# A change to a kernel

A Trainium2 kernel in raw Bass. Each change is traced through the code before it is run; then its result is given, and at the end why.

## The inputs

From the reference program:

~~~python
kernel_name = 'mk_adaln_d1_jaxref_r8_9d657c'
~~~

The reference program's inputs, by name, type and shape:

~~~text
L0_attn_x: float32 [16, 256, 256]
L0_attn_wq_codes: float32 [256, 2048]
L0_attn_wq_scales: float32 [8, 2048]
L0_attn_bq: float32 [2048]
L0_attn_wk_codes: float32 [256, 2048]
L0_attn_wk_scales: float32 [8, 2048]
L0_attn_bk: float32 [2048]
L0_attn_wv_codes: float32 [256, 2048]
L0_attn_wv_scales: float32 [8, 2048]
L0_attn_bv: float32 [2048]
L0_attn_wo_codes: float32 [2048, 256]
L0_attn_wo_scales: float32 [64, 256]
L0_attn_bo: float32 [256]
L0_ffn_W_fc: float32 [1024, 256]
L0_ffn_W_proj: float32 [256, 1024]
L0_c: float32 [16, 256]
L0_wmod: float32 [256, 1536]
~~~

## The kernel

This version passes the check below. Parts that the changes do not touch are left out, as marked.

~~~python
from contextlib import ExitStack
import numpy as np
import concourse.bass as bass
from concourse import mybir
F32 = mybir.dt.float32
F32R = mybir.dt.float32r
BF16 = mybir.dt.bfloat16
ALU = mybir.AluOpType
ACT = mybir.ActivationFunctionType
AX = mybir.AxisListType
P = 128
SA, CA1, GA, SB, CB1, GB, GABO = range(7)
NMOD = 7
def build_adaln_block(nc, x, wq_codes, wq_scales, bq, wk_codes, wk_scales, bk, wv_codes, wv_scales, bv,
                      wo_codes, wo_scales, bo, w_fc, w_proj, c, wmod, out):
    B, S, D = x.shape
    FEAT = wq_codes.shape[1]
    HD = 128
    H = FEAT // HD
    HID = w_fc.shape[0]
    BLOCK = D // wq_scales.shape[0]
    GROUP = 64
    DC = D // P
    NB = 2
    PAIRS = B // NB
    T = NB * S
    TC = T // P
    QC = S // P
    HC = HID // P
# ... lines 30 to 38 stand in the diff
        top = [base]
        def at(name, shape, dt, offset):
            return nc.alloc_sbuf_tensor_at(name, shape, dt, offset=offset)
        def room(nbytes):
            offset = top[0]
# ... lines 44 to 46 left out
        def own(name, shape, dt):
            return at(name, shape, dt, room(int(np.prod(shape[1:])) * (2 if dt == BF16 else 4)))
# ... lines 49 to 52 left out
        att0 = top[0]
# ... lines 54 to 57 left out
        pT0 = top[0]
        pT = [[own(f"pT_{p}{s}", [P, T], F32R) for s in range(NB)] for p in ("hi", "lo")]
# ... lines 60 to 62 left out
        x_in = at("x_in", [P, TC, D], F32, xin_at)
        vecT = at("vecT", [P, DC, T], F32, xin_at)
        relu = [at(f"relu{b}", [P, T], F32, xin_at + b * T * 4) for b in range(2)]
        ffn0 = top[0]
        x_res = own("x_res", [P, TC, D], F32)
# ... lines 68 to 75 stand in the diff
        neg_half = own("neg_half", [P, TC], F32)
        bqs = own("bqs", [P, H], F32)
        bks = own("bks", [P, H], F32)
        bvs = own("bvs", [P, H], F32)
        bos = own("bos", [P, DC], F32)
        mod = own("mod", [P, PAIRS, NMOD * DC, NB], F32)
        mod_ln1 = own("mod_ln1", [P, NMOD * DC, NB], F32)
        mod_y = own("mod_y", [P, NMOD * DC, NB], F32)
        neg_max = own("neg_max", [P, NB, QC], F32)
        row_sum = own("row_sum", [P, NB, QC], F32)
        row_inv = own("row_inv", [P, NB, QC], F32)
        stats = [own(f"stats{k}", [P, TC, 6], F32) for k in range(2)]
# ... lines 88 to 112 stand in the diff
        a_ps, b_ps = bank("a_ps"), bank("b_ps")
        s_ps = [bank(f"s_ps{s}") for s in range(NB)]
        t_ps = bank("t_ps")
        o_ps = bank("o_ps")
        fc_dram = nc.dram_tensor("fc_dram", (HC, P, DC * P), F32, kind="Internal").ap()
# ... lines 118 to 130 stand in the diff
        q_hi = sem("q_hi"); q_lo = sem("q_lo"); k_hi = sem("k_hi"); k_lo = sem("k_lo")
        v_hi = sem("v_hi"); v_lo = sem("v_lo")
        scores_ready = sem("scores_ready"); max_ready = sem("max_ready"); exp_done = sem("exp_done")
        inv_ready = sem("inv_ready"); norm_done = sem("norm_done")
# ... lines 135 to 141 left out
        xn_ready = [sem(f"xn_ready{k}") for k in range(2)]
        lnT_ready = [sem(f"lnT_ready{k}") for k in range(2)]
        ln_hi = [sem(f"ln_hi{k}") for k in range(2)]
        ln_f32 = [sem(f"ln_f32{k}") for k in range(2)]
# ... lines 146 to 152 stand in the diff
        zT_act = sem("zT_act"); zT_dve = sem("zT_dve"); ztr_ready = sem("ztr_ready")
        out_ready = sem("out_ready"); out_stored = sem("out_stored")
        x_pairs = x.rearrange("(p s) (c t) d -> p t (s c) d", s=NB, t=P)
        out_pairs = out.rearrange("(p s) (c t) d -> p t (s c) d", s=NB, t=P)
        def wait(eng, semaphore, value):
            if isinstance(value, int) and value <= 0:
# ... lines 159 to 167 stand in the diff
            return mats[m][2][part][:, d, c0:c0 + WB]
        def staged(t, m):
            return t[:, :].rearrange("p (h n) -> p h n", n=D) if m == "o" else t[:, :]
        block = ctx.enter_context(nc.Block())
        @block.sync
        def _(sp):
# ... lines 174 to 191 stand in the diff
                    sp.dma_start(staged(w_stage[b], m),
                                 wo_codes.rearrange("(h p) n -> p h n", p=P)[:, c0:c0 + HB, :]).then_inc(w_in[b], 16)
                    for g in range(P // BLOCK):
                        src = wo_scales.rearrange("(h g) n -> g h n", g=P // BLOCK)[g:g + 1, c0:c0 + HB, :]
                        sp.dma_start(staged(s_stage[b], m)[g * BLOCK:(g + 1) * BLOCK],
                                     src.to_broadcast([BLOCK, HB, D])).then_inc(w_in[b], 16)
                else:
                    codes, scales, _ = mats[m]
                    sp.dma_start(w_stage[b][:, :], codes[d * P:(d + 1) * P, c0:c0 + WB]).then_inc(w_in[b], 16)
                    for g in range(P // BLOCK):
# ... lines 202 to 207 stand in the diff
                sp.wait_ge(ln_lo[0], DC * p)
# ... lines 209 to 224 stand in the diff
                load_ffn(i)
                store(i)
# ... lines 227 to 230 left out
        def _(pool):
# ... lines 232 to 237 left out
            def product(j):
                m, d, c0 = blocks[j]
                pool.wait_ge(w_in[j % NST], 16 * (1 + P // BLOCK) * (j // NST + 1))
                pool.tensor_tensor(w_stage[j % NST][:, :], w_stage[j % NST][:, :], s_stage[j % NST][:, :],
                                   ALU.mult).then_inc(w_prod, 1)
# ... lines 243 to 258 stand in the diff
                    pool.wait_ge(inv_ready, NB * (N0 + h) + s + 1)
                    pool.tensor_tensor(prob[s][:, :, :], prob[s][:, :, :],
                                       row_inv[:, s, :].unsqueeze(2).to_broadcast([P, QC, S]),
                                       ALU.mult).then_inc(norm_done, 1)
            def ffn(p):
                for n in range(1, HC):
                    pool.wait_ge(h4_done, HC * p + n + 1)
                    if n >= 2:
                        pool.wait_ge(sum_done, (HC - 1) * p + n - 1)
                    pool.tensor_tensor(sq_sum[:, :], sq_sum[:, :], relu[n % 2][:, :],
# ... lines 269 to 275 stand in the diff
                        ffn(i)
                    slot(H * i, h)
# ... lines 278 to 281 left out
            for h in range(CUT, H):
                slot(H * (PAIRS - 1), h)
            rstd_of(1, PAIRS)
# ... lines 285 to 307 stand in the diff
                    act.activation(dst[0][:, d, :], vecT[:, d, :], ACT.Copy).then_inc(ln_hi[k], 1)
            def ln1_T(p):
                wait(act, v_ready, H * p)
                wait(act, k_ready, H * p)
                ln_T(0, p, hT)
# ... lines 313 to 335 left out
            def softmax_exp(N0, h, s):
                act.wait_ge(max_ready, NB * (N0 + h) + s + 1)
                wait(act, pT_ready, NB * (N0 + h - 1) + s + 1)
                for q in range(QC):
# ... lines 340 to 346 stand in the diff
                    split_o(N0, h - 2)
                if first:
                    first()
                if h >= 1:
# ... lines 351 to 362 stand in the diff
                act.wait_ge(ln_lo[0], DC * ln1_count)
                for s in range(NB):
                    act.activation(vecT[:, 0, s * S:(s + 1) * S], y_ps[0][:, s * S:(s + 1) * S], ACT.Identity,
                                   scale=mod_y[:, GA * DC, s:s + 1],
                                   bias=mod_y[:, GABO * DC, s:s + 1]).then_inc(yT_act, 1)
            def ffn(p):
                for n in range(HC):
# ... lines 370 to 378 left out
                    act.activation(pT[0][n % 2][:, :], sq[n % 2][:, :], ACT.Copy).then_inc(r_hi, 1)
                    act.activation((relu[n % 2] if n else sq_sum)[:, :], sq[n % 2][:, :], ACT.Square).then_inc(h4_done, 1)
                act.wait_ge(f2_done, HC * (p + 1))
                act.wait_ge(sum_done, (HC - 1) * (p + 1))
# ... lines 383 to 401 stand in the diff
                         first=(lambda: ffn(i)) if h == H + 4 else None,
                         second=(lambda: ln1_T(i + 1)) if h == H - 1 else
# ... lines 404 to 419 left out
        def _(dve):
# ... lines 421 to 437 left out
            def ln_apply(k, p, tile, dst):
                dve.wait_ge(rstd_ready[k], p + 1)
                for t in range(TC):
                    e = dve.tensor_scalar(dst[:, t, :], tile[:, t, :], mv[k][:, t, 0:1], rstd[k][:, t:t + 1],
                                          ALU.subtract, ALU.mult)
                e.then_inc(xn_ready[k], 1)
            def ln1_stats(p):
# ... lines 445 to 517 stand in the diff
                    for s in range(NB):
                        e = dve.tensor_scalar(vecT[:, d, s * S:(s + 1) * S], (a_ps, b_ps)[d][:, s * S:(s + 1) * S],
# ... lines 520 to 547 left out
            def row_max(N0, h, s):
                dve.wait_ge(scores_ready, NB * (N0 + h) + s + 1)
                wait(dve, exp_done, NB * (N0 + h - 1) + s + 1)
                dve.tensor_reduce(neg_max[:, s, :], s_ps[s][:, :].rearrange("p (q k) -> p q k", q=QC), AX.X,
                                  ALU.max, negate=True).then_inc(max_ready, 1)
            def row_inverse(N0, h, s):
# ... lines 554 to 560 stand in the diff
                    if h >= 2:
                        split_o(N0, h - 2)
                    first()
                if fill:
                    row_max(N0, h, 0)
                if h >= 2 and not first:
                    split_o(N0, h - 2)
                if h >= 1:
                    split_p(N0, h - 1, 0)
                if second:
                    second()
                if fill:
                    row_max(N0, h, 1)
# ... lines 574 to 584 stand in the diff
                dve.wait_ge(mody_set, p + 1)
                for s in range(NB):
# ... lines 587 to 620 left out
            def finish(p):
                dve.wait_ge(ztr_ready, p + 1)
                dve.wait_ge(rstd_ready[2], p + 1)
                for t in range(TC):
# ... lines 625 to 636 stand in the diff
                         second={H - 1: lambda: ln_T(0, i + 1, mod_ln1, CA1, SA, hT),
                                 H + 2: lambda: residual(i),
# ... lines 639 to 664 left out
        def _(pe):
            PARTS = ((0, 0), (0, 1), (1, 0))
            pe.wait_ge(ident_set, 1)
            pe.wait_ge(csilu, 3)
            for d in range(DC):
# ... lines 670 to 692 stand in the diff
                    for t in range(TC):
                        mm = pe.transpose((a_ps, b_ps)[d][:, t * P:(t + 1) * P], x_in[:, t, d * P:(d + 1) * P],
# ... lines 695 to 713 left out
            def k_proj(N0, h):
                wait(pe, k_lo, N0 + h)
                project(b_ps, wk, N0, h).then_inc(k_ready, 1)
            def v_proj(N0, m):
                pe.wait_ge(q_lo, N0 + m + 1)
                g = (m // 2) % (H // VG)
                for t in range(QC):
                    tok = (m % 2) * S + t * P
                    n = 0
                    for d in range(DC):
                        for a, b in PARTS:
                            mm = pe.matmul(a_ps[:, t * VG * HD:(t + 1) * VG * HD], hT[a][:, d, tok:tok + P],
                                           wv[b][:, d, g * VG * HD:(g + 1) * VG * HD],
                                           start=n == 0, stop=n == 3 * DC - 1)
                            n += 1
                mm.then_inc(v_ready, 1)
            def scores(N0, h, s):
                pe.wait_ge(q_lo, N0 + h + 1)
                pe.wait_ge(k_lo, N0 + h + 1)
                wait(pe, exp_done, NB * (N0 + h - 1) + s + 1)
                for q in range(QC):
                    for n, (a, b) in enumerate(PARTS):
                        mm = pe.matmul(s_ps[s][:, q * S:(q + 1) * S], qT[a][:, s * S + q * P:s * S + (q + 1) * P],
                                       kT[b][:, s * S:(s + 1) * S], start=n == 0, stop=n == 2)
                mm.then_inc(scores_ready, 1)
# ... lines 739 to 759 left out
            def out_proj(N0, h, p):
                pe.wait_ge(o_lo, N0 + h + 1)
                if h % H == 0:
                    wait(pe, yT_act, NB * p)
                    wait(pe, yT_dve, p)
                for d in range(DC):
                    for n, (a, b) in enumerate(PARTS):
# ... lines 767 to 775 stand in the diff
                    scores(N0, h, 1)
                if before:
                    before()
                if proj and before is None:
# ... lines 780 to 791 stand in the diff
                    p_times_v(N0, h - 1, 0)
                if proj:
# ... lines 794 to 820 stand in the diff
                                   start=True, stop=True)
                mm.then_inc(ms_ready, 1)
# ... lines 823 to 825 left out
                back_transpose(ytr_ready)
            def z_back(p):
# ... lines 828 to 842 stand in the diff
                    if h == H - 1:
                        def before():
# ... lines 845 to 867 left out
                    else:
                        before = middle = None
                    if h == H + 4:
                        pe.wait_ge(v_lo, N0 + h + 1)
# ... lines 872 to 879 stand in the diff
                slot(N0, h, p, fill=h < H, proj=h < H - 1)
            out_proj(N0, H - 1, p)
# ... lines 882 to 890 left out
def kernel(**inputs):
# ... lines 892 to 897 left out
    for name in _INS:
        a = _np.ascontiguousarray(inputs[name])
        arrays[f"in_{name}"] = a
        args.append(nc.dram_tensor(f"in_{name}", a.shape, _mybir.dt.from_np(a.dtype), kind="ExternalInput").ap())
    shape = inputs["L0_attn_x"].shape
    args.append(nc.dram_tensor("out_dram", shape, _mybir.dt.float32, kind="ExternalOutput").ap())
# ... lines 904 to 906 left out
~~~

## The check

Each version is built for the chip and then run in the instruction-level simulator with its race detector on. The run must end, and the outputs must be finite and agree with the reference within bounds. A version can fail by a data race, a semaphore race, a deadlock, NaN or inf, wrong values, a read of memory that it has not written, or a refusal by the build. The simulator fills memory that was never written with NaN and refuses most reads of bytes that still belong to an earlier tile.

## Change 1, to the kernel above

~~~diff
--- before.py
+++ after.py
@@ -30,9 +30,11 @@
     VG = 2
     LN_EPS = 1e-5
     RMS_EPS = float(np.finfo(np.float32).eps)
-    CUT = 5
-    WB = 1024
+    CUT = 11
+    WB = 512
     NST = 3
+    NFW = 3
+    TP = 2 * HID * D // P // WB
     ctx = ExitStack()
     with ctx:
         base = (int(nc.sbuf_base) + 31) // 32 * 32
@@ -68,8 +70,9 @@
         h2T = [own(f"h2T_{p}", [P, DC, T], F32R) for p in ("hi", "lo")]
         sq = [own(f"sq{b}", [P, T], F32) for b in range(2)]
         sq_sum = own("sq_sum", [P, T], F32)
-        fc_c = [own(f"fc_c{b}", [P, DC, P], F32R) for b in range(2)]
-        pj_c = [own(f"pj_c{b}", [P, D], F32R) for b in range(2)]
+        fc_c = [own(f"fc_c{b}", [P, DC, P], F32R) for b in range(NFW)]
+        pj_c = [own(f"pj_c{b}", [P, D], F32R) for b in range(NFW)]
+        ffn_end = top[0]
         ident = own("ident", [P, P], F32)
         wait_here = own("wait_here", [P, 2], F32)
         ones = own("ones", [P, 2], F32)
@@ -88,25 +91,34 @@
         mv = [own(f"mv{k}", [P, TC, 2], F32) for k in range(2)]
         veps = [own(f"veps{k}", [P, TC], F32) for k in range(3)]
         rstd = [own(f"rstd{k}", [P, TC], F32) for k in range(3)]
-        stage = (top[0] + 31) // 32 * 32 - 0
-        w_stage = [at(f"w_stage{b}", [P, WB], F32, ffn0 + b * 2 * WB * 4) for b in range(2)]
-        s_stage = [at(f"s_stage{b}", [P, WB], F32, ffn0 + (b * 2 + 1) * WB * 4) for b in range(2)]
-        w_stage.append(at("w_stage2", [P, WB], F32, pT0))
-        s_stage.append(at("s_stage2", [P, WB], F32, pT0 + WB * 4))
-        tern = at("tern", [P, HID * D // P], F32, att0)
-        tern_bf = at("tern_bf", [P, HID * D // P], BF16, att0 + 8192)
-        tern_sg = at("tern_sg", [P, HID * D // P], F32, att0 + 12288)
-        ternT = at("ternT", [P, HID * D // P], F32R, att0 + 20480)
-        NG = HID * D // P // GROUP
-        tsum = at("tsum", [P, NG], F32, att0 + 28672)
-        tscb = at("tscb", [P, NG], BF16, att0 + 28672 + 128)
-        tsc = at("tsc", [P, NG], F32, att0 + 28672 + 256)
-        tcut = at("tcut", [P, NG], F32, att0 + 28672 + 384)
-        wmod_t = [at(f"wmod{k}", [P, 6 * D], F32, off) for k, off in enumerate((ffn0 + 4 * WB * 4, pT0 + 8192))]
-        c_t = at("c_t", [B, D], F32, att0 + 29184)
-        c_e = at("c_e", [B, D], F32, att0 + 30208)
-        c_s = at("c_s", [B, D], F32, att0 + 31232 - 0)
-        cT = at("cT", [P, DC, B], F32, att0 + 32256)
+        after = [ffn0]
+        def over(name, shape, dt):
+            offset = after[0]
+            after[0] += (int(np.prod(shape[1:])) * (2 if dt == BF16 else 4) + 31) // 32 * 32
+            assert after[0] <= ffn_end
+            return at(name, shape, dt, offset)
+        w_stage = [over(f"w_stage{b}", [P, WB], F32) for b in range(NST)]
+        s_stage = [over(f"s_stage{b}", [P, WB], F32) for b in range(NST)]
+        wmod_at = after[0]
+        NG = WB // GROUP
+        tern = [over(f"tern{b}", [P, WB], F32) for b in range(2)]
+        tern_bf = over("tern_bf", [P, WB], BF16)
+        tern_sg = over("tern_sg", [P, WB], F32)
+        tern_q = over("tern_q", [P, WB], F32)
+        tsum = over("tsum", [P, NG], F32)
+        tscb = over("tscb", [P, NG], BF16)
+        tsc = over("tsc", [P, NG], F32)
+        tcut = over("tcut", [P, NG], F32)
+        ternT = over("ternT", [P, WB], F32)
+        M1 = 2 * D
+        wmod1 = [at(f"wmod1_{k}", [P, M1], F32, wmod_at + k * M1 * 4) for k in range(DC)]
+        wmod2 = [at(f"wmod2_{k}", [P, 6 * D - M1], F32, wmod_at + DC * M1 * 4 + k * (6 * D - M1) * 4)
+                 for k in range(DC)]
+        assert wmod_at + DC * 6 * D * 4 <= ffn_end
+        c_t = at("c_t", [B, D], F32, pT0)
+        c_e = at("c_e", [B, D], F32, pT0 + D * 4)
+        c_s = at("c_s", [B, D], F32, pT0 + 2 * D * 4)
+        cT = at("cT", [P, DC, B], F32, pT0 + 3 * D * 4)
         def bank(name):
             return ctx.enter_context(nc.psum_tensor(name, [P, 512], F32))
         y_ps = [bank(f"y_ps{d}") for d in range(DC)]
@@ -118,13 +130,14 @@
         pj_dram = nc.dram_tensor("pj_dram", (HC, P, D), F32, kind="Internal").ap()
         def sem(name):
             return ctx.enter_context(nc.semaphore(name))
-        small_in = sem("small_in"); x0_in = sem("x0_in"); wmod_in = sem("wmod_in"); c_in = sem("c_in")
+        small_in = sem("small_in"); x0_in = sem("x0_in"); wmod1_in = sem("wmod1_in"); wmod2_in = sem("wmod2_in"); c_in = sem("c_in")
         tern_in = sem("tern_in"); w_in = [sem(f"w_in{b}") for b in range(NST)]
         const_set = sem("const_set"); ident_set = sem("ident_set")
         cexp = sem("cexp"); csilu = sem("csilu"); cT_ps_ready = sem("cT_ps_ready"); cT_ready = sem("cT_ready")
-        mod_ps_ready = sem("mod_ps_ready"); mod_set = sem("mod_set")
+        mod_ps_ready = sem("mod_ps_ready"); mod2_ps_ready = sem("mod2_ps_ready"); mod_set = sem("mod_set")
         bq_set = sem("bq_set")
-        t_bf = sem("t_bf"); t_dve = sem("t_dve"); t_sg = sem("t_sg"); t_abs = sem("t_abs"); t_q = sem("t_q"); t_tr = sem("t_tr")
+        t_bf = sem("t_bf"); t_dve = sem("t_dve"); t_sg = sem("t_sg"); t_abs = sem("t_abs"); t_q = sem("t_q")
+        t_sc = sem("t_sc"); t_gt = sem("t_gt"); t_tr = sem("t_tr")
         t_ev = sem("t_ev"); t_out = sem("t_out")
         w_prod = sem("w_prod"); w_hi = sem("w_hi"); w_lo = sem("w_lo")
         q_ready = sem("q_ready"); k_ready = sem("k_ready"); v_ready = sem("v_ready")
@@ -146,7 +159,8 @@
         ln_lo = [sem(f"ln_lo{k}") for k in range(2)]
         modl_set = sem("modl_set"); mody_set = sem("mody_set")
         yT_act = sem("yT_act"); yT_dve = sem("yT_dve"); ytr_ready = sem("ytr_ready"); x1_done = sem("x1_done")
-        fw_in = [sem(f"fw_in{b}") for b in range(2)]
+        fc_in = [sem(f"fc_in{b}") for b in range(NFW)]
+        pj_in = [sem(f"pj_in{b}") for b in range(NFW)]
         f1_ready = sem("f1_ready"); relu_done = sem("relu_done"); sq_done = sem("sq_done")
         r_hi = sem("r_hi"); r_lo = sem("r_lo"); h4_done = sem("h4_done"); sum_done = sem("sum_done")
         f2_done = sem("f2_done"); ms_ready = sem("ms_ready")
@@ -159,9 +173,22 @@
                 return
             eng.wait_ge(semaphore, value)
         mats = {"q": (wq_codes, wq_scales, wq), "k": (wk_codes, wk_scales, wk), "v": (wv_codes, wv_scales, wv)}
-        blocks = [(m, d, c0) for c0 in range(0, FEAT, WB) for m in "qkv" for d in range(DC)]
         HB = WB // D
-        blocks += [("o", 0, h0) for h0 in range(0, H, HB)]
+        QB = FEAT // WB
+        blocks = [(m, d, 0) for m in "qkv" for d in range(DC)]
+        FIRST = len(blocks)
+        for n in range(QB):
+            blocks += [("o", 0, h0) for h0 in range(n * H // QB, (n + 1) * H // QB, HB)]
+            if n + 1 < QB:
+                blocks += [(m, d, (n + 1) * WB) for m in "qkv" for d in range(DC)]
+        per_slot = [4, 2, 2, 2, 2, 2, 2, 3, 3, 2, 2]
+        assert len(per_slot) == CUT and FIRST + sum(per_slot) == len(blocks)
+        jobs = [list(range(FIRST + sum(per_slot[:h]), FIRST + sum(per_slot[:h + 1]))) for h in range(CUT)]
+        def tern_source(k):
+            if k < TP // 2:
+                return w_fc.rearrange("(c p) n -> p c n", p=P)[:, 2 * k:2 * k + 2, :]
+            k -= TP // 2
+            return w_proj.rearrange("(r p) n -> p r n", p=P)[:, :, 2 * k * P:(2 * k + 2) * P]
         def weight_tile(part, m, d, c0):
             if m == "o":
                 return wo[part][:, c0:c0 + HB, :]
@@ -174,18 +201,10 @@
             sp.dma_start(c_t[:, :], c).then_inc(c_in, 16)
             sp.dma_start(x_in[:, :, :], x_pairs[0]).then_inc(xin_loaded, 16)
             for k in range(DC):
-                sp.dma_start(wmod_t[k][:, :], wmod[k * P:(k + 1) * P, :]).then_inc(wmod_in, 16)
-            for t, src in ((bqs, bq), (bks, bk), (bvs, bv), (bos, bo)):
-                with nc.allow_non_contiguous_dma("biases by head"):
-                    sp.dma_start(t[:, :], src.rearrange("(h p) -> p h", p=P)).then_inc(small_in, 16)
-            for j, (m, d, c0) in enumerate(blocks):
+                sp.dma_start(wmod1[k][:, :], wmod[k * P:(k + 1) * P, 0:M1]).then_inc(wmod1_in, 16)
+            def load_block(j):
+                m, d, c0 = blocks[j]
                 b = j % NST
-                if j == NST:
-                    fct = ternT[:, :].bitcast(F32).rearrange("p (c n) -> p c n", c=HC)
-                    sp.wait_ge(t_ev, 4)
-                    sp.dma_start(fc_dram.rearrange("c p n -> p c n"), fct).then_inc(t_out, 16)
-                    sp.wait_ge(t_ev, 8)
-                    sp.dma_start(pj_dram.rearrange("c p n -> p c n"), fct).then_inc(t_out, 16)
                 if j >= NST:
                     sp.wait_ge(w_lo, j - NST + 1)
                 if m == "o":
@@ -202,6 +221,31 @@
                         r = d * (P // BLOCK) + g
                         sp.dma_start(s_stage[b][g * BLOCK:(g + 1) * BLOCK, :],
                                      scales[r:r + 1, c0:c0 + WB].to_broadcast([BLOCK, WB])).then_inc(w_in[b], 16)
+            for j in range(FIRST):
+                load_block(j)
+                if j == NST - 1:
+                    for t, src in ((bqs, bq), (bks, bk), (bvs, bv), (bos, bo)):
+                        with nc.allow_non_contiguous_dma("biases by head"):
+                            sp.dma_start(t[:, :], src.rearrange("(h p) -> p h", p=P)).then_inc(small_in, 16)
+            for k in range(DC):
+                sp.dma_start(wmod2[k][:, :], wmod[k * P:(k + 1) * P, M1:]).then_inc(wmod2_in, 16)
+            for h in range(CUT):
+                for j in jobs[h]:
+                    load_block(j)
+                k = h - 1
+                if 0 <= k < TP:
+                    if k < 2:
+                        sp.wait_ge(mod2_ps_ready, 1)
+                    else:
+                        sp.wait_ge(t_bf, k - 1)
+                    sp.dma_start(tern[k % 2][:, :].rearrange("p (r n) -> p r n", r=2),
+                                 tern_source(k)).then_inc(tern_in, 16)
+                k = h - 3
+                if 0 <= k < TP:
+                    sp.wait_ge(t_ev, k + 1)
+                    dst, n = (fc_dram, k) if k < TP // 2 else (pj_dram, k - TP // 2)
+                    sp.dma_start(dst[2 * n:2 * n + 2].rearrange("c p n -> p c n"),
+                                 ternT[:, :].rearrange("p (c n) -> p c n", c=2)).then_inc(t_out, 16)
             def load_x_res(p):
                 sp.dma_start(x_res[:, :, :], x_pairs[p]).then_inc(xres_loaded, 16)
             def load_x_in(p):
@@ -209,16 +253,21 @@
                 sp.dma_start(x_in[:, :, :], x_pairs[p]).then_inc(xin_loaded, 16)
             def load_ffn(p):
                 for n in range(HC):
-                    if n >= 2:
-                        sp.wait_ge(f2_done, HC * p + n - 1)
-                    sp.dma_start(fc_c[n % 2][:, :, :].bitcast(F32).rearrange("p d n -> p (d n)"),
-                                 fc_dram[n]).then_inc(fw_in[n % 2], 16)
-                    sp.dma_start(pj_c[n % 2][:, :].bitcast(F32), pj_dram[n]).then_inc(fw_in[n % 2], 16)
+                    b = n % NFW
+                    if n >= NFW:
+                        sp.wait_ge(f1_ready, HC * p + n - NFW + 1)
+                    sp.dma_start(fc_c[b][:, :, :].bitcast(F32).rearrange("p d n -> p (d n)"),
+                                 fc_dram[n]).then_inc(fc_in[b], 16)
+                    if n >= NFW:
+                        sp.wait_ge(f2_done, HC * p + n - NFW + 1)
+                    sp.dma_start(pj_c[b][:, :].bitcast(F32), pj_dram[n]).then_inc(pj_in[b], 16)
             def store(p):
                 sp.wait_ge(out_ready, p + 1)
                 sp.dma_start(out_pairs[p], x_res[:, :, :]).then_inc(out_stored, 16)
                 sp.wait_ge(out_stored, 16 * (p + 1))
             sp.wait_ge(w_lo, len(blocks))
+            sp.wait_ge(t_tr, TP)
+            sp.wait_ge(t_out, 16 * TP)
             load_x_res(0)
             with sp.Fori(0, PAIRS - 1) as i:
                 load_x_in(i + 1)
@@ -243,16 +292,18 @@
             def rstd_of(k, count):
                 pool.wait_ge(var_ready[k], count)
                 pool.tensor_tensor(rstd[k][:, :], veps[k][:, :], neg_half[:, :], ALU.pow).then_inc(rstd_ready[k], 1)
-            rstd_of(0, 1)
-            for w in range(2):
-                pool.wait_ge(t_sg, w + 1)
-                pool.wait_ge(t_dve, 4 * w + 3)
+            def ternary(k):
                 g = tern_sg[:, :].rearrange("p (g n) -> p g n", n=GROUP)
+                pool.wait_ge(t_sg, k + 1)
+                pool.wait_ge(t_sc, k + 1)
                 pool.tensor_tensor(g, g, tsc[:, :].unsqueeze(2).to_broadcast([P, NG, GROUP]),
                                    ALU.mult).then_inc(t_q, 1)
-            for j in range(len(blocks)):
-                if j >= 1:
-                    pool.wait_ge(w_prod, j)
+                pool.wait_ge(t_gt, k + 1)
+                pool.wait_ge(t_q, 2 * k + 1)
+                pool.tensor_tensor(tern_q[:, :], tern_q[:, :], tern_sg[:, :], ALU.mult).then_inc(t_q, 1)
+            product(0)
+            rstd_of(0, 1)
+            for j in range(1, FIRST):
                 product(j)
             def slot(N0, h):
                 for s in range(NB):
@@ -269,7 +320,11 @@
                                        ALU.add).then_inc(sum_done, 1)
                 rstd_of(2, p + 1)
             for h in range(CUT):
+                for j in jobs[h]:
+                    product(j)
                 slot(0, h)
+                if 0 <= h - 2 < TP:
+                    ternary(h - 2)
             with pool.Fori(0, PAIRS - 1) as i:
                 for h in range(CUT, H + CUT):
                     if h == H + 4:
@@ -285,23 +340,22 @@
             ffn(PAIRS - 1)
         @block.scalar
         def _(act):
-            act.dma_start(tern[:, :].rearrange("p (r n) -> p r n", n=D),
-                          w_fc.rearrange("(r p) n -> p r n", p=P)).then_inc(tern_in, 16)
             act.wait_ge(c_in, 16)
             act.activation(c_e[:, :], c_t[:, :], ACT.Exp, scale=-1.0).then_inc(cexp, 1)
-            for w in range(2):
-                act.wait_ge(tern_in, 16 * (w + 1))
-                if w:
-                    act.wait_ge(t_tr, 4)
-                    act.wait_ge(t_dve, 4)
-                act.activation(tern_bf[:, :], tern[:, :], ACT.Copy).then_inc(t_bf, 1)
-                act.wait_ge(t_bf, w + 1)
+            def split_weights(j):
+                m, d, c0 = blocks[j]
+                act.wait_ge(w_prod, j + 1)
+                act.activation(weight_tile(0, m, d, c0), staged(w_stage[j % NST], m), ACT.Copy,
+                               scale=HD ** -0.5 if m == "q" else 1.0).then_inc(w_hi, 1)
+            def ternary(k):
+                act.wait_ge(tern_in, 16 * (k + 1))
+                wait(act, t_q, 2 * k)
+                wait(act, t_gt, k)
+                act.activation(tern_bf[:, :], tern[k % 2][:, :], ACT.Copy).then_inc(t_bf, 1)
+                act.wait_ge(t_bf, k + 1)
                 act.activation(tern_sg[:, :], tern_bf[:, :], ACT.Sign).then_inc(t_sg, 1)
-                act.activation(tern[:, :], tern_bf[:, :], ACT.Abs).then_inc(t_abs, 1)
-                if w == 0:
-                    act.wait_ge(t_tr, 4)
-                    act.dma_start(tern[:, :].rearrange("p (r n) -> p r n", n=HID),
-                                  w_proj.rearrange("(r p) n -> p r n", p=P)).then_inc(tern_in, 16)
+                wait(act, t_tr, k)
+                act.activation(tern_q[:, :], tern_bf[:, :], ACT.Abs).then_inc(t_abs, 1)
             def ln_T(k, p, dst):
                 for d in range(DC):
                     act.wait_ge(ln_f32[k], DC * p + d + 1)
@@ -340,7 +394,7 @@
                     e = act.activation(prob[s][:, q, :], s_ps[s][:, q * S:(q + 1) * S], ACT.Exp,
                                        bias=neg_max[:, s, q:q + 1], accum_out=row_sum[:, s, q:q + 1])
                 e.then_inc(exp_done, 1)
-            def slot(N0, h, fill=True, first=None, second=None):
+            def slot(N0, h, fill=True, first=None, second=None, gap=lambda n: None):
                 if fill:
                     split_v(N0, h)
                 if h >= 2:
@@ -351,12 +405,16 @@
                     split_p(N0, h - 1, 0)
                 if fill:
                     softmax_exp(N0, h, 0)
+                gap(0)
                 if second:
                     second()
+                gap(1)
                 if h >= 1:
                     split_p(N0, h - 1, 1)
+                gap(2)
                 if fill:
                     softmax_exp(N0, h, 1)
+                gap(3)
             def after_y(p, ln1_count):
                 act.wait_ge(wo_done, H * (p + 1))
                 act.wait_ge(mody_set, p + 1)
@@ -383,19 +441,18 @@
                 for s in range(NB):
                     act.activation(vecT[:, 0, s * S:(s + 1) * S], a_ps[:, s * S:(s + 1) * S], ACT.Copy,
                                    scale=mod_y[:, GB * DC, s:s + 1]).then_inc(zT_act, 1)
-            for j, (m, d, c0) in enumerate(blocks):
-                act.wait_ge(w_prod, j + 1)
-                act.activation(weight_tile(0, m, d, c0), staged(w_stage[j % NST], m), ACT.Copy,
-                               scale=HD ** -0.5 if m == "q" else 1.0).then_inc(w_hi, 1)
+            for j in range(FIRST):
+                split_weights(j)
+            ln1_T(0)
             act.wait_ge(bq_set, 1)
-            act.wait_ge(t_out, 32)
-            ln1_T(0)
             split_q(0, 0)
             split_k(0, 0)
             for h in range(CUT):
-                slot(0, h)
+                slot(0, h, gap=lambda n: [split_weights(j) for j in jobs[h][n:n + 1]])
                 split_q(0, h + 1)
                 split_k(0, h + 1)
+                if 0 <= h - 2 < TP:
+                    ternary(h - 2)
             with act.Fori(0, PAIRS - 1) as i:
                 for h in range(CUT, H + CUT):
                     slot(H * i, h,
@@ -445,73 +502,78 @@
                 dve.wait_ge(xin_loaded, 16 * (p + 1))
                 ln_stats(0, p, x_in, None)
             ln1_stats(0)
-            modv = mod[:, :, :, :].rearrange("p q (k d) s -> p q k d s", d=DC)
-            dve.wait_ge(small_in, 64)
-            dve.wait_ge(mod_ps_ready, 1)
-            mod_ps = t_ps[:, 0:6 * DC * B].rearrange("p (k q s) -> p q k s", k=6 * DC, s=NB)
-            for q in range(PAIRS):
-                e = dve.tensor_copy(mod[:, q, 0:6 * DC, :], mod_ps[:, q, :, :])
-            e.then_inc(mod_set, 1)
-            dve.wait_ge(mod_set, 1)
-            for k in (CA1, CB1):
-                e = dve.tensor_scalar(mod[:, :, k * DC:(k + 1) * DC, :], mod[:, :, k * DC:(k + 1) * DC, :],
-                                      1.0, None, ALU.add)
-            e.then_inc(mod_set, 1)
-            n_set = 2
-            sign = mod[:, :, GABO * DC:(GABO + 1) * DC, :]
-            for k in (GB, GA):
-                g = mod[:, :, k * DC:(k + 1) * DC, :]
-                dve.wait_ge(mod_set, n_set)
-                dve.tensor_scalar(sign, g, 0.0, 2.0, ALU.is_ge, ALU.mult).then_inc(mod_set, 1)
-                dve.wait_ge(mod_set, n_set + 1)
-                dve.tensor_scalar(sign, sign, -1.0, None, ALU.add).then_inc(mod_set, 1)
-                dve.wait_ge(mod_set, n_set + 2)
-                dve.tensor_tensor(g, g, sign, ALU.mult).then_inc(mod_set, 1)
-                dve.wait_ge(mod_set, n_set + 3)
-                dve.scalar_tensor_tensor(g, g, 0.25, sign, ALU.max, ALU.mult).then_inc(mod_set, 1)
-                n_set += 4
-            dve.wait_ge(mod_set, n_set)
-            for d in range(DC):
-                e = dve.tensor_scalar(mod[:, :, GABO * DC + d, :], mod[:, :, GA * DC + d, :], bos[:, d:d + 1],
-                                      None, ALU.mult)
-            e.then_inc(mod_set, 1)
-            n_set += 1
-            dve.tensor_scalar(bqs[:, :], bqs[:, :], HD ** -0.5, None, ALU.mult).then_inc(bq_set, 1)
-            def copy_mod(dst, p):
-                return dve.tensor_copy(dst[:, :, :], mod[:, p, :, :])
-            dve.wait_ge(mod_set, n_set)
-            copy_mod(mod_ln1, 0).then_inc(modl_set, 1)
-            ln_apply(0, 0, x_in, x_in)
-            NGRP = NG
-            for w in range(2):
-                bfg = tern_bf[:, :].rearrange("p (g n) -> p g n", n=GROUP)
-                dve.wait_ge(t_bf, w + 1)
-                dve.tensor_reduce(tsum[:, :], bfg, AX.X, ALU.add, apply_absolute_value=True).then_inc(t_dve, 1)
-                dve.wait_ge(t_dve, 4 * w + 1)
-                dve.tensor_scalar(tscb[:, :], tsum[:, :], 1.0 / GROUP, None, ALU.mult).then_inc(t_dve, 1)
-                dve.wait_ge(t_dve, 4 * w + 2)
-                dve.tensor_scalar(tsc[:, :], tscb[:, :], float(np.float32(1.0011717677116394e-08)), None,
-                                  ALU.max).then_inc(t_dve, 1)
-                dve.wait_ge(t_dve, 4 * w + 3)
-                dve.tensor_scalar(tcut[:, :], tsc[:, :], 257.0 / 512.0, None, ALU.mult).then_inc(t_dve, 1)
-                dve.wait_ge(t_dve, 4 * w + 4)
-                tg = tern[:, :].rearrange("p (g n) -> p g n", n=GROUP)
-                dve.wait_ge(t_abs, w + 1)
-                dve.tensor_tensor(tg, tg, tcut[:, :].unsqueeze(2).to_broadcast([P, NGRP, GROUP]),
-                                  ALU.is_gt).then_inc(t_q, 1)
-                dve.wait_ge(t_q, 3 * w + 2)
-                dve.tensor_tensor(tern[:, :], tern[:, :], tern_sg[:, :], ALU.mult).then_inc(t_q, 1)
-                for n in range(4):
-                    dve.wait_ge(t_tr, 4 * w + n + 1)
-                    if w and n == 0:
-                        dve.wait_ge(t_out, 16)
-                    dve.tensor_copy(ternT[:, n * 512:(n + 1) * 512], (a_ps, b_ps, s_ps[0], s_ps[1])[n][:, :])\
-                        .then_inc(t_ev, 1)
-            for j, (m, d, c0) in enumerate(blocks):
+            def split_weights(j):
+                m, d, c0 = blocks[j]
                 dve.wait_ge(w_hi, j + 1)
                 dve.scalar_tensor_tensor(weight_tile(1, m, d, c0), staged(w_stage[j % NST], m),
                                          HD ** -0.5 if m == "q" else 1.0, weight_tile(0, m, d, c0).bitcast(F32),
                                          ALU.mult, ALU.subtract).then_inc(w_lo, 1)
+            modv = mod[:, :, :, :].rearrange("p q (k d) s -> p q k d s", d=DC)
+            def copy_mod(dst, p):
+                return dve.tensor_copy(dst[:, :, :], mod[:, p, :, :])
+            def first_modulation():
+                dve.wait_ge(mod_ps_ready, 1)
+                ps = t_ps[:, 0:2 * DC * B].rearrange("p (k q s) -> p k q s", k=2 * DC, s=NB)
+                for k in range(2 * DC):
+                    if k < CA1 * DC:
+                        e = dve.tensor_copy(mod[:, :, k, :], ps[:, k, :, :])
+                    else:
+                        e = dve.tensor_scalar(mod[:, :, k, :], ps[:, k, :, :], 1.0, None, ALU.add)
+                e.then_inc(mod_set, 1)
+                dve.wait_ge(mod_set, 1)
+                copy_mod_ln1 = dve.tensor_copy(mod_ln1[:, 0:2 * DC, :], mod[:, 0, 0:2 * DC, :])
+                copy_mod_ln1.then_inc(modl_set, 1)
+            def second_modulation():
+                dve.wait_ge(mod2_ps_ready, 1)
+                ps = b_ps[:, 0:4 * DC * B].rearrange("p (k q s) -> p k q s", k=4 * DC, s=NB)
+                for k in range(2 * DC, 6 * DC):
+                    if k // DC == CB1:
+                        e = dve.tensor_scalar(mod[:, :, k, :], ps[:, k - 2 * DC, :, :], 1.0, None, ALU.add)
+                    else:
+                        e = dve.tensor_copy(mod[:, :, k, :], ps[:, k - 2 * DC, :, :])
+                e.then_inc(mod_set, 1)
+                n_set = 2
+                sign = mod[:, :, GABO * DC:(GABO + 1) * DC, :]
+                for k in (GB, GA):
+                    g = mod[:, :, k * DC:(k + 1) * DC, :]
+                    dve.wait_ge(mod_set, n_set)
+                    dve.tensor_scalar(sign, g, 0.0, 2.0, ALU.is_ge, ALU.mult).then_inc(mod_set, 1)
+                    dve.wait_ge(mod_set, n_set + 1)
+                    dve.tensor_scalar(sign, sign, -1.0, None, ALU.add).then_inc(mod_set, 1)
+                    dve.wait_ge(mod_set, n_set + 2)
+                    dve.tensor_tensor(g, g, sign, ALU.mult).then_inc(mod_set, 1)
+                    dve.wait_ge(mod_set, n_set + 3)
+                    dve.scalar_tensor_tensor(g, g, 0.25, sign, ALU.max, ALU.mult).then_inc(mod_set, 1)
+                    n_set += 4
+                dve.wait_ge(mod_set, n_set)
+                for d in range(DC):
+                    e = dve.tensor_scalar(mod[:, :, GABO * DC + d, :], mod[:, :, GA * DC + d, :], bos[:, d:d + 1],
+                                          None, ALU.mult)
+                e.then_inc(mod_set, 1)
+                dve.wait_ge(mod_set, n_set + 1)
+            ln_apply(0, 0, x_in, x_in)
+            first_modulation()
+            def ternary(k):
+                dve.wait_ge(t_bf, k + 1)
+                dve.tensor_reduce(tsum[:, :], tern_bf[:, :].rearrange("p (g n) -> p g n", n=GROUP), AX.X, ALU.add,
+                                  apply_absolute_value=True).then_inc(t_dve, 1)
+                dve.wait_ge(t_dve, 3 * k + 1)
+                dve.tensor_scalar(tscb[:, :], tsum[:, :], 1.0 / GROUP, None, ALU.mult).then_inc(t_dve, 1)
+                dve.wait_ge(t_dve, 3 * k + 2)
+                wait(dve, t_q, 2 * k)
+                dve.tensor_scalar(tsc[:, :], tscb[:, :], float(np.float32(1.0011717677116394e-08)), None,
+                                  ALU.max).then_inc(t_sc, 1)
+                dve.wait_ge(t_sc, k + 1)
+                dve.tensor_scalar(tcut[:, :], tsc[:, :], 257.0 / 512.0, None, ALU.mult).then_inc(t_dve, 1)
+                dve.wait_ge(t_dve, 3 * k + 3)
+                dve.wait_ge(t_abs, k + 1)
+                tg = tern_q[:, :].rearrange("p (g n) -> p g n", n=GROUP)
+                dve.tensor_tensor(tg, tg, tcut[:, :].unsqueeze(2).to_broadcast([P, NG, GROUP]),
+                                  ALU.is_gt).then_inc(t_gt, 1)
+            def ternary_out(k):
+                dve.wait_ge(t_tr, k + 1)
+                wait(dve, t_out, 16 * k)
+                dve.tensor_copy(ternT[:, :], b_ps[:, :]).then_inc(t_ev, 1)
             def ln_T(k, p, mod_tile, scale_row, bias_row, dst):
                 dve.wait_ge(lnT_ready[k], p + 1)
                 for d in range(DC):
@@ -554,7 +616,7 @@
                 dve.wait_ge(exp_done, NB * (N0 + h) + s + 1)
                 wait(dve, norm_done, NB * (N0 + h - 1) + s + 1)
                 dve.reciprocal(row_inv[:, s, :], row_sum[:, s, :]).then_inc(inv_ready, 1)
-            def slot(N0, h, fill=True, proj=True, first=None, second=None):
+            def slot(N0, h, fill=True, proj=True, first=None, second=None, gap=lambda n: None):
                 if fill:
                     split_v(N0, h)
                 if first:
@@ -574,11 +636,16 @@
                     row_inverse(N0, h, 0)
                 if h >= 1:
                     split_p(N0, h - 1, 1)
+                gap(0)
                 if fill:
                     row_inverse(N0, h, 1)
+                gap(1)
                 if proj:
                     split_q(N0, h + 1)
+                gap(2)
+                if proj:
                     split_k(N0, h + 1)
+                gap(3)
             def after_y(p, ln1_count):
                 dve.wait_ge(wo_done, H * (p + 1))
                 dve.wait_ge(ln_lo[0], DC * ln1_count)
@@ -625,12 +692,22 @@
                     e = dve.scalar_tensor_tensor(x_res[:, t, :], (a_ps, b_ps)[t // 2][:, (t % 2) * D:(t % 2 + 1) * D],
                                                  rstd[2][:, t:t + 1], x_res[:, t, :], ALU.mult, ALU.add)
                 e.then_inc(out_ready, 1)
-            dve.wait_ge(t_out, 32)
+            for j in range(4):
+                split_weights(j)
             ln_T(0, 0, mod_ln1, CA1, SA, hT)
+            for j in range(4, FIRST):
+                split_weights(j)
+            dve.wait_ge(small_in, 64)
+            dve.tensor_scalar(bqs[:, :], bqs[:, :], HD ** -0.5, None, ALU.mult).then_inc(bq_set, 1)
+            dve.wait_ge(bq_set, 1)
             split_q(0, 0)
             split_k(0, 0)
             for h in range(CUT):
-                slot(0, h)
+                slot(0, h, first=(lambda: ternary_out(h - 3)) if 0 <= h - 3 < TP else None,
+                     second=second_modulation if h == 1 else None,
+                     gap=lambda n: [split_weights(j) for j in jobs[h][n:n + 1]])
+                if 0 <= h - 2 < TP:
+                    ternary(h - 2)
             with dve.Fori(0, PAIRS - 1) as i:
                 for h in range(CUT, H + CUT):
                     slot(H * i, h, first=(lambda: ffn(i)) if h == H + 4 else None,
@@ -670,23 +747,29 @@
                 mm = pe.transpose(t_ps[:, d * B:(d + 1) * B], c_s[:, d * P:(d + 1) * P], ident[0:B, 0:B])
             mm.then_inc(cT_ps_ready, 1)
             pe.wait_ge(cT_ready, 1)
-            pe.wait_ge(wmod_in, 16 * DC)
-            for m in range(6 * DC):
+            pe.wait_ge(wmod1_in, 16 * DC)
+            for m in range(2 * DC):
                 for k in range(DC):
-                    mm = pe.matmul(t_ps[:, m * B:(m + 1) * B], wmod_t[k][:, m * P:(m + 1) * P], cT[:, k, :],
+                    mm = pe.matmul(t_ps[:, m * B:(m + 1) * B], wmod1[k][:, m * P:(m + 1) * P], cT[:, k, :],
                                    start=k == 0, stop=k == DC - 1)
             mm.then_inc(mod_ps_ready, 1)
-            for w in range(2):
-                pe.wait_ge(t_q, 3 * w + 3)
-                for n in range(4):
-                    if w:
-                        pe.wait_ge(t_ev, n + 1)
-                    for j in range(4):
-                        q = 4 * n + j
-                        col = (q // 2) * D + (q % 2) * P if w == 0 else (q % 2) * HID + (q // 2) * P
-                        mm = pe.transpose((a_ps, b_ps, s_ps[0], s_ps[1])[n][:, j * P:(j + 1) * P],
-                                          tern[:, col:col + P], ident[:, :])
-                    mm.then_inc(t_tr, 1)
+            def second_modulation():
+                pe.wait_ge(k_lo, 2)
+                pe.wait_ge(wmod2_in, 16 * DC)
+                for m in range(4 * DC):
+                    for k in range(DC):
+                        mm = pe.matmul(b_ps[:, m * B:(m + 1) * B], wmod2[k][:, m * P:(m + 1) * P], cT[:, k, :],
+                                       start=k == 0, stop=k == DC - 1)
+                mm.then_inc(mod2_ps_ready, 1)
+            def ternary(h, k):
+                pe.wait_ge(k_lo, h + 1)
+                pe.wait_ge(t_q, 2 * k + 2)
+                for c2 in range(2):
+                    for d in range(DC):
+                        col = c2 * D + d * P if k < TP // 2 else d * 2 * P + c2 * P
+                        mm = pe.transpose(b_ps[:, (c2 * DC + d) * P:(c2 * DC + d + 1) * P],
+                                          tern_q[:, col:col + P], ident[:, :])
+                mm.then_inc(t_tr, 1)
             def ln_transpose(k, p):
                 pe.wait_ge(xn_ready[k], p + 1)
                 for d in range(DC):
@@ -767,9 +850,12 @@
                         mm = pe.matmul(y_ps[d][:, :], wo[a][:, h % H, d * P:(d + 1) * P], oT[b][:, :],
                                        start=h % H == 0 and n == 0, stop=h % H == H - 1 and n == 2)
                 mm.then_inc(wo_done, 1)
-            def slot(N0, h, p, fill=True, proj=True, before=None, middle=None):
-                if fill:
+            def slot(N0, h, p, fill=True, proj=True, before=None, middle=None, early=None, free_b=None,
+                     scored=False):
+                if fill and not scored:
                     scores(N0, h, 0)
+                if early:
+                    early()
                 if h >= 1:
                     transpose_p(N0, h - 1, 0)
                 if fill:
@@ -780,12 +866,18 @@
                     q_proj(N0, h + 1)
                 if h >= 1:
                     transpose_p(N0, h - 1, 1)
-                if h >= 2:
+                if h >= 2 and not scored:
                     out_proj(N0, h - 2, p)
                 if middle:
+                    p_times_v(N0, h - 1, 0)
                     middle()
-                if proj and before is not None:
                     q_proj(N0, h + 1)
+                    k_proj(N0, h + 1)
+                    p_times_v(N0, h - 1, 1)
+                    v_proj(N0, h + 1)
+                    return
+                if free_b:
+                    free_b()
                 if proj:
                     k_proj(N0, h + 1)
                 if h >= 1:
@@ -794,27 +886,40 @@
                     v_proj(N0, h + 1)
                 if h >= 1:
                     p_times_v(N0, h - 1, 1)
-            def ffn(p):
+            def ffn(p, N0=None, h=None):
+                def first(n):
+                    pe.wait_ge(fc_in[n % NFW], 16 * (loads(n % NFW) * p + n // NFW + 1))
+                    if n >= 2:
+                        pe.wait_ge(sq_done, HC * p + n - 1)
+                    for d in range(DC):
+                        for b in range(2):
+                            mm = pe.matmul(s_ps[n % 2][:, :], fc_c[n % NFW][:, d, :], h2T[b][:, d, :],
+                                           start=d == 0 and b == 0, stop=d == DC - 1 and b == 1)
+                    mm.then_inc(f1_ready, 1)
+                def second(n):
+                    pe.wait_ge(pj_in[n % NFW], 16 * (loads(n % NFW) * p + n // NFW + 1))
+                    pe.wait_ge(r_lo, HC * p + n + 1)
+                    for d in range(DC):
+                        for b in range(2):
+                            mm = pe.matmul((a_ps, b_ps)[d][:, :], pj_c[n % NFW][:, d * P:(d + 1) * P],
+                                           pT[b][n % 2][:, :], start=n == 0 and b == 0,
+                                           stop=n == HC - 1 and b == 1)
+                    mm.then_inc(f2_done, 1)
+                def loads(b):
+                    return len(range(b, HC, NFW))
                 pe.wait_ge(ln_lo[1], DC * (p + 1))
-                for n in range(HC + 1):
-                    if n < HC:
-                        pe.wait_ge(fw_in[n % 2], 16 * (HC * p + n // 2 * 2 + 2))
-                        if n >= 2:
-                            pe.wait_ge(sq_done, HC * p + n - 1)
-                        for d in range(DC):
-                            for b in range(2):
-                                mm = pe.matmul(s_ps[n % 2][:, :], fc_c[n % 2][:, d, :], h2T[b][:, d, :],
-                                               start=d == 0 and b == 0, stop=d == DC - 1 and b == 1)
-                        mm.then_inc(f1_ready, 1)
-                    if n >= 1:
-                        m = n - 1
-                        pe.wait_ge(r_lo, HC * p + m + 1)
-                        for d in range(DC):
-                            for b in range(2):
-                                mm = pe.matmul((a_ps, b_ps)[d][:, :], pj_c[m % 2][:, d * P:(d + 1) * P],
-                                               pT[b][m % 2][:, :], start=m == 0 and b == 0,
-                                               stop=m == HC - 1 and b == 1)
-                        mm.then_inc(f2_done, 1)
+                first(0)
+                first(1)
+                if h:
+                    out_proj(N0, h - 2, p + 1)
+                for n in range(2, HC):
+                    first(n)
+                    second(n - 2)
+                second(HC - 2)
+                if h:
+                    pe.wait_ge(sq_done, HC * p + HC - 1)
+                    scores(N0, h, 0)
+                second(HC - 1)
                 pe.wait_ge(sum_done, (HC - 1) * (p + 1))
                 for t in range(TC):
                     mm = pe.matmul(o_ps[:, 2 * t:2 * t + 2], sq_sum[:, t * P:(t + 1) * P], ones[:, :],
@@ -828,15 +933,25 @@
                 pe.wait_ge(zT_act, NB * (p + 1))
                 pe.wait_ge(zT_dve, p + 1)
                 back_transpose(ztr_ready)
-            pe.wait_ge(t_ev, 8)
             ln_transpose(0, 0)
-            pe.wait_ge(w_lo, len(blocks))
             pe.wait_ge(ln_lo[0], DC)
+            pe.wait_ge(w_lo, 2)
             q_proj(0, 0)
+            pe.wait_ge(w_lo, 4)
             k_proj(0, 0)
+            pe.wait_ge(w_lo, FIRST)
             v_proj(0, 0)
             for h in range(CUT):
-                slot(0, h, 0)
+                if h >= 1:
+                    pe.wait_ge(w_lo, jobs[h - 1][-1] + 1)
+                k = h - 3
+                if h == 1:
+                    slot(0, h, 0, early=second_modulation, free_b=lambda: pe.wait_ge(mod_set, 2))
+                elif 0 <= k < TP:
+                    slot(0, h, 0, early=lambda: ternary(h, k), free_b=lambda: pe.wait_ge(t_ev, k + 1))
+                else:
+                    slot(0, h, 0)
+            pe.wait_ge(w_lo, len(blocks))
             with pe.Fori(0, PAIRS - 1) as i:
                 for h in range(CUT, H + CUT):
                     N0 = H * i
@@ -872,8 +987,8 @@
                         pe.wait_ge(k_lo, N0 + h + 1)
                         pe.wait_ge(exp_done, NB * (N0 + h))
                         pe.wait_ge(o_lo, N0 + h - 1)
-                        ffn(i)
-                    slot(N0, h, i if h < H + 2 else i + 1, before=before, middle=middle)
+                        ffn(i, N0, h)
+                    slot(N0, h, i if h < H + 2 else i + 1, before=before, middle=middle, scored=h == H + 4)
             p = PAIRS - 1
             N0 = H * p
             for h in range(CUT, H + 1):
~~~

### Trace

1. The hunks, in order.
   - Constants: CUT 11, WB 512, NFW 3, TP.
   - fc_c and pj_c become three deep. Staging, ternary and wmod buffers overlay `ffn0`..`ffn_end`; the c tiles move to pT0.
   - Semaphores: wmod1_in, wmod2_in, mod2_ps_ready, t_sc, t_gt, fc_in, pj_in.
   - Blocks are regrouped into `jobs`. SP interleaves block loads, tern loads on `tern_in`, and stores on `t_out`.
   - Pool, ACT and DVE get `ternary(k)`, and ACT and DVE the `gap` hooks.
   - DVE splits the modulation in two. PE gets `second_modulation`, `ternary` and a reordered `slot` and `ffn`.

2. Sizes. The old evacuation of 4*512 columns gives HID*D/P = 2048. With D = 256 that is HID = 1024, HC = 8, DC = 2, TP = 8. T = 512 and H = 16, so QB = 4 and HB = 2. FIRST = 6, and the remainder is 8+8+8+2 = 26. `per_slot` sums to 4+12+6+4 = 26, so the assert holds.

3. Bytes of the overlay. The FFN region is 4096+8192+4096+2048+3072+3072 = 24576. The `over` tiles take 12288 of staging, then 4096+1024+2048+2048+128+2048, for 23680. The wmod tiles end at 12288+12288 = 24576, exactly at the bound. Both asserts hold.

4. Does a tern tile destroy wmod early? tern0 and tern1 lie on wmod1, and tern_bf onward lies on wmod2. The loads for k < 2 wait `mod2_ps_ready`, whose matmuls come after every wmod read. Closed. cT sits at pT0+3072, inside pT_hi1. PE reads it in slot 1's `early`, ahead of `transpose_p(0, ...)`, and split_p must follow those transposes, so cT is read in time.

5. Can the weight ring lock up? Pool runs products 6, 7, 8, 9 before slot 0's normalisation. Load 9 waits w_lo 7, which is block 6, split at gap(0) of slot 0 on ACT and DVE. Nothing printed before that gap needs Pool's slot 0 work. In slot 1, load 11 waits w_lo 9, met in slot 0. In slot 7 with three jobs (22..24), load 24 waits w_lo 22, which is block 21 of slot 6. The prologue's load 5 waits w_lo 3, and DVE splits blocks 0..3 before `ln_T`. No cycle.

6. Are weights present when used? PE slot 3 projects head 4 from blocks 8..13 and waits w_lo 14. Slot 7 projects head 8 from blocks 16..21 and waits 22. Head 12 comes after the full wait of 32. out_proj(0) in slot 2 needs block 6, and 12 are done. These line up.

7. b_ps. `ternary(h, k)` waits `k_lo, h + 1`, so head h's K has been split out. `free_b` waits `t_ev, k + 1` before `k_proj(h+1)`. For slot 1, `pe.wait_ge(mod_set, 2)` follows the DVE copies out of b_ps. No engine meets another in the bank.

8. Ternary buffers. ACT rewrites tern_bf and tern_sg after t_q 2k and t_gt k, and tern_q after t_tr k. DVE rewrites tsc after t_q 2k. ternT is rewritten after `t_out, 16 * k`, and store k follows t_ev k+1, so stores are one at a time and each t_out value has one meaning. The fc columns c2*D+d*P and proj columns d*2P+c2*P match the loads. Values are unchanged.

9. Modulation. mod_ln1 gets only rows 0:2*DC, and the first layer norm reads SA and CA1, rows 0 to 3. bos is read in slot 1, after small_in 64. The remaining rows are filled before later copies.

10. FFN. first(n) waits `fc_in[n % 3]`. The reload of a slot waits f1_ready n-2, which already passed the previous fc_in wait. The pj side waits f2_done n-2 in the same way. Loads per pair are 3, 3, 2, matching `loads(b)`. The early scores into s_ps[0] wait sq_done HC-1 = 7, covering first(6). `out_proj(N0, h-2, p+1)` follows the o_lo wait kept outside. Each of these semaphores has at most one unfinished DMA.

11. Does `tern_in` have the same property? SP runs `tern_source(k)` loads with `.then_inc(tern_in, 16)` at slot k+1. Before the load it waits only `mod2_ps_ready` for k = 0 and 1, and `sp.wait_ge(t_bf, k - 1)` from k = 2. The sole consumer is ACT: `act.wait_ge(tern_in, 16 * (k + 1))`.
    - First trips: load 0 is issued in SP's slot 1. Then come blocks 12 and 13, waiting w_lo 10 and 11, then load 1 behind the already met mod2_ps_ready. ACT's wait for 16 stands at the end of its slot 2. No wait on load 0's completion precedes load 1's issue, and w_lo 11 concerns block 10 only.
    - Middle trip, k = 4: load 4 waits t_bf 3, so loads 0, 1 and 2 have landed (48). Load 3 may be unfinished. ACT then waits for 64 to use load 3, while load 4 can also add increments.

12. Could the shared SP queue order them? The Trainium skill's DMA page says completion is not FIFO per issuing engine. It also says two in-flight DMAs sharing a semaphore can satisfy the earlier wait with the later one's engine completions, and asks for one semaphore per in-flight slot. tern0 and tern1 are two slots with one semaphore. Unless something else shows that load 0 has landed, the wait of 16 can therefore pass with part of tern0 unwritten.

13. Could a transitive order help? Load 1's predecessors are SP's block waits and mod2_ps_ready. DVE's w_lo and PE's modulation never consume `tern_in`. The old code issued its second load after t_tr 4, which depended on the first. That link is gone.

14. The reordered PE `middle` path runs p_times_v(0), middle, q, k, p_times_v(1), v. ACT and DVE split p(h-1, 0) before `second`, so its inputs exist. Part of `before` and `middle` is left out, so nothing is built on it.

15. Weighing. Space, weight ring, PSUM banks and FFN close. The remaining fault is two DMAs in flight on `tern_in`, with a wait at the intermediate count, met first at ACT's `ternary(0)`. Wide timing slack would hide stale data in a plain run, but a detector working from ordering should report the semaphore. The forecast is a semaphore race. The doubt is whether the detector credits queue order.

Verdict before the run: it fails with a semaphore race (chance of passing: 35 in 100).

### Result

The version passed the check.

## Why change 1 passed

A near version failed with a data race:

~~~text
PsumBankConflict: PSUM bank conflict (core 0): PE WRITE(b_ps) and the earlier DVE READ(b_ps) both use PSUM bank 3, partitions 0-31, and nothing orders them: the earlier instruction is DVE instruction #60 and engine PE is only synchronized with DVE instructions through #52.
Prior Instruction I-2322 : DVE TensorCopy out=[dt.float32@mod_97_set+22:[[224, 128], [28, 8], [1, 2]]] in=[dt.float32@b_ps_set+112:[[512, 128], [1, 16]]]  update:S[mod_set]++1
[cut]
~~~

From that version to this one:

~~~diff
--- before.py
+++ after.py
@@ -110,5 +110,5 @@
         tsc = over("tsc", [P, NG], F32)
         tcut = over("tcut", [P, NG], F32)
-        ternT = own("ternT", [P, WB], F32R) if False else over("ternT", [P, WB], F32)
+        ternT = over("ternT", [P, WB], F32)
         M1 = 2 * D
         wmod1 = [at(f"wmod1_{k}", [P, M1], F32, wmod_at + k * M1 * 4) for k in range(DC)]
@@ -851,5 +851,6 @@
                                        start=h % H == 0 and n == 0, stop=h % H == H - 1 and n == 2)
                 mm.then_inc(wo_done, 1)
-            def slot(N0, h, p, fill=True, proj=True, before=None, middle=None, early=None, scored=False):
+            def slot(N0, h, p, fill=True, proj=True, before=None, middle=None, early=None, free_b=None,
+                     scored=False):
                 if fill and not scored:
                     scores(N0, h, 0)
@@ -876,4 +877,6 @@
                     v_proj(N0, h + 1)
                     return
+                if free_b:
+                    free_b()
                 if proj:
                     k_proj(N0, h + 1)
@@ -942,6 +945,12 @@
                 if h >= 1:
                     pe.wait_ge(w_lo, jobs[h - 1][-1] + 1)
-                slot(0, h, 0, early=second_modulation if h == 1 else
-                     (lambda: ternary(h, h - 3)) if 0 <= h - 3 < TP else None)
+                k = h - 3
+                if h == 1:
+                    slot(0, h, 0, early=second_modulation, free_b=lambda: pe.wait_ge(mod_set, 2))
+                elif 0 <= k < TP:
+                    slot(0, h, 0, early=lambda: ternary(h, k), free_b=lambda: pe.wait_ge(t_ev, k + 1))
+                else:
+                    slot(0, h, 0)
+            pe.wait_ge(w_lo, len(blocks))
             with pe.Fori(0, PAIRS - 1) as i:
                 for h in range(CUT, H + CUT):
~~~

The easiest place to break is b_ps in slots 1 and 3 to 10. It is borrowed there for modulation or ternary transposes, and then `k_proj(N0, h + 1)` overwrites it. In slot 1, `second_modulation` on PE waits `k_lo, 2` before writing. DVE then reads b_ps in eight instructions (k = 4 to 11; those for CB1 are `tensor_scalar` adds, the rest copies), the last with `e.then_inc(mod_set, 1)`. `first_modulation` gives count 1, so `free_b=lambda: pe.wait_ge(mod_set, 2)` holds PE until that last read is done.

The near version had no `free_b`. Its message gives the last reader as DVE #60, a TensorCopy at `b_ps_set+112` updating `mod_set`. With B = 16, offset 112 is k = 11. PE was synchronised only through #52, exactly eight instructions short. The message does not print the writing instruction; it is likely the first matmul of `k_proj`, whose own `k_lo` wait was already met.

The same hunk adds `pe.wait_ge(t_ev, k + 1)` for the DVE copy into ternT. It also adds `pe.wait_ge(w_lo, len(blocks))` after the slots. A failure from the lack of either is not run, and neither is in the message.

The deciding rule is from the message: two engines on one bank and the same partitions need an ordering. The Trainium skill's PSUM page states the same per bank and quadrant.

The trace in hindsight. Step 7 had the real risk and closed it correctly. The orderings found in steps 11 to 13 leave out what ACT has already waited for when it comes to its `tern_in` wait; the forecast drawn from them in step 15 is the false step. It took `act.wait_ge(tern_in, 16 * (k + 1))`, with load k + 1 possibly in flight, for something the checker reports. The pass shows that it did not; likely because ACT has by then waited, through `w_prod` and Pool's `w_in` waits, for block loads that SP issued behind load k. The printed hint is that SP issues the loads of `jobs[k + 2]` between tern loads k and k + 1, and that ACT waits `w_prod` for those blocks before its `tern_in` wait; step 15 raised the doubt about queue order but ranked against it.

On the chip the same block loads stand between: by the Trainium skill's DMA page each engine's increment lands only after that engine's earlier writes, so ACT's wait for them covers load k. The Trainium skill's DMA page says an early wait can be filled by a later DMA's engine completions and asks for one semaphore per in-flight slot. The effect on a chip is not run. Recounting the bytes, block numbers and FFN waits changes nothing else.

To carry over. When a change borrows a PSUM bank between two existing uses, check both ends: the borrower's wait on the old reader, and the next owner's wait on the borrower's last read. Before judging a wait on a semaphore shared by two in-flight DMAs of one queue, look at what the waiter has already waited for: later DMAs of that queue on the same DMA engines can show that the first has landed.
